# Value projection computed transposed with a per-partition bias, then turned into the attention layout by DMA transposes, with buffers and semaphores rearranged

A Trainium2 kernel in raw Bass for eight cores, reviewed for correctness before it was run.

## The reference

~~~python
import numpy as np
import jax
import jax.numpy as jnp
def _softmax(x, axis=-1):
    return jax.nn.softmax(x, axis=axis)
def _gelu(x):
    return jax.nn.gelu(x, approximate=True)
def _silu(x):
    return jax.nn.silu(x)
def _sigmoid(x):
    return jax.nn.sigmoid(x)
def _layernorm(x, axis=-1, eps=1e-5):
    m = jnp.mean(x, axis=axis, keepdims=True)
    v = jnp.var(x, axis=axis, keepdims=True)
    return (x - m) / jnp.sqrt(v + eps)
def _scatter_add(tgt, idx, src, axis=0):
    return tgt.at[idx].add(src)
def _segment_sum(src, seg, n):
    return jax.ops.segment_sum(src, seg, n)
kernel_name = 'mk_seq_postln_d1_jaxref_2048_fbcebd'
def setup_inputs(seed: int = 0):
    np.random.seed(seed)
    _w = jnp.asarray
    def _L0_attn_setup():
        import jax, jax.numpy as jnp
        import numpy as np
        D_MODEL = 2048
        N_HEADS = 16
        HEAD_DIM = D_MODEL // N_HEADS
        NEG_BIG = -1e+30
        key = jax.random.key(seed)
        ks = jax.random.split(key, 9)
        B, T = (2, 2048)
        s_in = 1.0 / np.sqrt(D_MODEL)
        s_hd = 1.0 / np.sqrt(D_MODEL)
        return {'q_input': jax.random.normal(ks[0], (B, T, D_MODEL), dtype=jnp.float32), 'Wq': jax.random.normal(ks[1], (D_MODEL, D_MODEL), dtype=jnp.float32) * s_in, 'bq': jnp.zeros((D_MODEL,), dtype=jnp.float32), 'Wk': jax.random.normal(ks[2], (HEAD_DIM, D_MODEL), dtype=jnp.float32) * s_in, 'bk': jnp.zeros((HEAD_DIM,), dtype=jnp.float32), 'Wv': jax.random.normal(ks[3], (HEAD_DIM, D_MODEL), dtype=jnp.float32) * s_in, 'bv': jnp.zeros((HEAD_DIM,), dtype=jnp.float32), 'Wo': jax.random.normal(ks[4], (D_MODEL, D_MODEL), dtype=jnp.float32) * s_hd, 'bo': jnp.zeros((D_MODEL,), dtype=jnp.float32)}
    _L0_attn_in = _L0_attn_setup()
    def _L0_ffn_setup():
        import jax, jax.numpy as jnp
        import numpy as np
        B, S, D, H = (4, 2048, 2048, 8192)
        def fwht(x):
            orig_shape = x.shape
            n = orig_shape[-1]
            x = x.reshape(-1, n)
            h = 1
            while h < n:
                xb = x.reshape(-1, n // (2 * h), 2, h)
                a = xb[:, :, 0, :]
                b = xb[:, :, 1, :]
                x = jnp.stack([a + b, a - b], axis=2).reshape(-1, n)
                h *= 2
            scale = jnp.asarray(1.0 / np.sqrt(n), dtype=x.dtype)
            return (x * scale).reshape(orig_shape)
        key = jax.random.key(seed)
        kx, k1, k2, k3 = jax.random.split(key, 4)
        x = jax.random.normal(kx, (B, S, D), dtype=jnp.float32)
        W1 = jax.random.normal(k1, (H, D), dtype=jnp.float32) * (1.0 / np.sqrt(D))
        W2 = jax.random.normal(k2, (D, H), dtype=jnp.float32) * (1.0 / np.sqrt(H))
        W3 = jax.random.normal(k3, (H, D), dtype=jnp.float32) * (1.0 / np.sqrt(D))
        return {'x': x, 'W1': W1, 'W2': W2, 'W3': W3}
    _L0_ffn_in = _L0_ffn_setup()
    _d = {
        "L0_attn_q_input": _L0_attn_in["q_input"],
        "L0_attn_Wq": _L0_attn_in["Wq"],
        "L0_attn_bq": _L0_attn_in["bq"],
        "L0_attn_Wk": _L0_attn_in["Wk"],
        "L0_attn_bk": _L0_attn_in["bk"],
        "L0_attn_Wv": _L0_attn_in["Wv"],
        "L0_attn_bv": _L0_attn_in["bv"],
        "L0_attn_Wo": _L0_attn_in["Wo"],
        "L0_attn_bo": _L0_attn_in["bo"],
        "L0_ffn_W1": _L0_ffn_in["W1"],
        "L0_ffn_W2": _L0_ffn_in["W2"],
        "L0_ffn_W3": _L0_ffn_in["W3"],
    }
    _x0 = _d["L0_attn_q_input"]
    _d["L0_attn_q_input"] = jax.random.normal(jax.random.fold_in(jax.random.key(seed), 1), (2, 4096, 2048), dtype=_x0.dtype)
    del _x0
    return _d
def reference(L0_attn_q_input, L0_attn_Wq, L0_attn_bq, L0_attn_Wk, L0_attn_bk, L0_attn_Wv, L0_attn_bv, L0_attn_Wo, L0_attn_bo, L0_ffn_W1, L0_ffn_W2, L0_ffn_W3):
    def _L0_attn_ref(q_input, Wq, bq, Wk, bk, Wv, bv, Wo, bo):
        import jax, jax.numpy as jnp
        import numpy as np
        D_MODEL = 2048
        N_HEADS = 16
        HEAD_DIM = D_MODEL // N_HEADS
        NEG_BIG = -1e+30
        B, T, _ = q_input.shape
        scale = 1.0 / np.sqrt(HEAD_DIM)
        q = (q_input @ Wq.T + bq).reshape(B, T, N_HEADS, HEAD_DIM).transpose(0, 2, 1, 3)
        k = q_input @ Wk.T + bk
        v = q_input @ Wv.T + bv
        pos = jnp.arange(T)
        mask = pos[None, :] < pos[:, None]
        scores = jnp.einsum('bhtd,bsd->bhts', q, k) * scale
        scores = jnp.where(mask[None, None, :, :], scores, NEG_BIG)
        attn = jax.nn.softmax(scores, axis=-1)
        row_valid = jnp.any(mask, axis=-1)
        attn = attn * row_valid[None, None, :, None].astype(attn.dtype)
        out = jnp.einsum('bhts,bsd->bhtd', attn, v)
        out = out.transpose(0, 2, 1, 3).reshape(B, T, D_MODEL)
        out = out @ Wo.T + bo
        return out
    def _L0_ffn_ref(x, W1, W2, W3):
        import jax, jax.numpy as jnp
        import numpy as np
        B, S, D, H = (4, 2048, 2048, 8192)
        def fwht(x):
            orig_shape = x.shape
            n = orig_shape[-1]
            x = x.reshape(-1, n)
            h = 1
            while h < n:
                xb = x.reshape(-1, n // (2 * h), 2, h)
                a = xb[:, :, 0, :]
                b = xb[:, :, 1, :]
                x = jnp.stack([a + b, a - b], axis=2).reshape(-1, n)
                h *= 2
            scale = jnp.asarray(1.0 / np.sqrt(n), dtype=x.dtype)
            return (x * scale).reshape(orig_shape)
        up_gate = jnp.einsum('bsd,hd->bsh', x, W1)
        up_lin = jnp.einsum('bsd,hd->bsh', x, W3)
        hidden = jax.nn.silu(up_gate) * up_lin
        hidden = fwht(hidden)
        out = jnp.einsum('bsh,dh->bsd', hidden, W2)
        return out
    x = L0_attn_q_input
    x = _layernorm(x + _L0_attn_ref(x, L0_attn_Wq, L0_attn_bq, L0_attn_Wk, L0_attn_bk, L0_attn_Wv, L0_attn_bv, L0_attn_Wo, L0_attn_bo), axis=-1)
    x = _layernorm(x + _L0_ffn_ref(x, L0_ffn_W1, L0_ffn_W2, L0_ffn_W3), axis=-1)
    return x
~~~

## The kernel before

This version passed the check below.

Parts that the change does not touch are left out, as marked.

~~~python
import contextlib
import numpy as np
import ml_dtypes
import concourse.bass as bass
import concourse.mybir as mybir
from concourse.alu_op_type import AluOpType as ALU
from concourse.bass_utils import run_bass_kernel_spmd
F32 = mybir.dt.float32
BF16 = mybir.dt.bfloat16
U8 = mybir.dt.uint8
I32 = mybir.dt.int32
AF = mybir.ActivationFunctionType
AX = mybir.AxisListType
B, T, D, HN, HD, HF = 2, 4096, 2048, 16, 128, 8192
DC = D // 128
J = 8
NG = 4
SC = float(1.0 / np.sqrt(128.0))
FW = float(1.0 / np.sqrt(8192.0))
EPS_LN = 1.0e-5
SUM_LOW = float(np.float32(1e-20).view(np.int32))
SUM_HIGH = float(np.float32(1e20).view(np.int32))
def build_program():
    nc = bass.Bass("TRN2", target_bir_lowering=False)
    XBT = nc.dram_tensor("XBT", [D, T], BF16, kind="ExternalInput")
    XW = nc.dram_tensor("XW", [128, DC * 1536], BF16, kind="ExternalInput")
    XOWN = nc.dram_tensor("XOWN", [1024, D], F32, kind="ExternalInput")
    WQH = nc.dram_tensor("WQH", [12, 128, DC * 128], BF16, kind="ExternalInput")
    WKS = nc.dram_tensor("WKS", [128, DC * 128], BF16, kind="ExternalInput")
    WVS = nc.dram_tensor("WVS", [128, DC * 128], BF16, kind="ExternalInput")
    WOS = nc.dram_tensor("WOS", [4, 128, 16 * 512], BF16, kind="ExternalInput")
    W1S = nc.dram_tensor("W1S", [64, 128, DC * 128], BF16, kind="ExternalInput")
    W3S = nc.dram_tensor("W3S", [64, 128, DC * 128], BF16, kind="ExternalInput")
    W2S = nc.dram_tensor("W2S", [4, 32, 128, 1024], BF16, kind="ExternalInput")
    BQC = nc.dram_tensor("BQC", [128, 16], F32, kind="ExternalInput")
    BKC = nc.dram_tensor("BKC", [128, 1], F32, kind="ExternalInput")
    BVR = nc.dram_tensor("BVR", [128, 128], F32, kind="ExternalInput")
    BOR = nc.dram_tensor("BOR", [128, D], F32, kind="ExternalInput")
    CONSTI = nc.dram_tensor("CONSTI", [128, 256], BF16, kind="ExternalInput")
    MASKI = nc.dram_tensor("MASKI", [128, 128], BF16, kind="ExternalInput")
    EPSI = nc.dram_tensor("EPSI", [128, 2], F32, kind="ExternalInput")
    OUT = nc.dram_tensor("OUT", [J, 128, D], F32, kind="ExternalOutput")
    X1D = nc.dram_tensor("X1D", [J, 128, D], F32)
    stack = contextlib.ExitStack()
    with stack:
        ent = stack.enter_context
        def sem(name):
            return ent(nc.semaphore(name))
        GA = ent(nc.sbuf_tensor("GA", [128, 209920], U8))
        CB = ent(nc.sbuf_tensor("CB", [128, 256], BF16))
        BQ = ent(nc.sbuf_tensor("BQ", [128, 16], F32))
        BK = ent(nc.sbuf_tensor("BK", [128, 1], F32))
        BVB = ent(nc.sbuf_tensor("BVB", [128, 128], F32))
        RS = ent(nc.sbuf_tensor("RS", [128, 136], F32))
        BAD = ent(nc.sbuf_tensor("BAD", [128, 4], F32))
        BADB = ent(nc.sbuf_tensor("BADB", [128, 2], BF16))
        FLAG = ent(nc.sbuf_tensor("FLAG", [128, 1], I32))
        LNS = ent(nc.sbuf_tensor("LNS", [128, 256], F32))
        EPSB = ent(nc.sbuf_tensor("EPSB", [128, 2], F32))
        PS = ent(nc.psum_tensor("PS", [128, 4096], F32))
        pb = [PS[:, i * 512:i * 512 + 512] for i in range(8)]
        dCB = sem("dCB")
        dMask = sem("dMask")
        dBQ = sem("dBQ")
        dEPS = sem("dEPS")
        dBK = sem("dBK")
        dBV = sem("dBV")
        dBO = sem("dBO")
        dWK = sem("dWK")
        dWV = sem("dWV")
        dXW = [sem("dXW%d" % i) for i in range(16)]
        dWQH = [sem("dWQH%d" % i) for i in range(6)]
        dXTB = [sem("dXTB%d" % i) for i in range(3)]
        dR = [sem("dR%d" % i) for i in range(8)]
        dWO = [sem("dWO%d" % i) for i in range(4)]
        dAT = [sem("dAT%d" % i) for i in range(2)]
        dX1T = sem("dX1T")
        dW1 = [sem("dW1%d" % i) for i in range(3)]
        dW3 = [sem("dW3%d" % i) for i in range(3)]
        dX1W = sem("dX1W")
# ... lines 81 to 96 left out
        vQ = sem("vQ")
        vV = sem("vV")
        vWarm = sem("vWarm")
        vInit = sem("vInit")
# ... lines 101 to 138 left out
        vSet = sem("vSet")
        zStopped = sem("zStopped")
        zCleared = sem("zCleared")
        block = ent(nc.Block())
        GB = GA.bitcast(BF16)
        GF = GA.bitcast(F32)
        def vb(off, n):
            return GB[:, off // 2: off // 2 + n]
        def vf(off, n):
            return GF[:, off // 4: off // 4 + n]
        O_R = 0
        O_WO = 65536
        O_B = 131072
        O_C = 163840
        O_KT = 163840
        O_VP = 172032
        O_MASK = 180736
        O_PB = 181248
        O_AN = 191488
        O_SAFE = 193536
        O_BO = 197632
        O_XTM = 205824
        O_XTB = 0
        O_WK = 49152
        O_WQ = 57344
        O_XW = 81920
        R = vf(O_R, J * D)
        kT = vb(O_KT, 4096)
        VW = 136
        vP = vb(O_VP, 32 * VW)
        vP3 = vP.rearrange("p (s x) -> p s x", x=VW)
        maskP = vb(O_MASK, 128)
        NP = 10
        pbuf = [vb(O_PB + i * 1024, 512) for i in range(NP)]
        attn = [vb(O_AN + i * 1024, 512) for i in range(2)]
        bo = vf(O_BO, 2048)
        x1tm = vb(O_XTM, 2048)
        q5 = vb(O_B, DC * 1024).rearrange("p (k g x h) -> p k g x h", k=J, g=NG, h=4)
        q4r = vb(O_B, DC * 1024).rearrange("p (k g x) -> p k g x", k=J, g=NG)
        x1T4 = vb(O_B, DC * 1024).rearrange("p (k c x) -> p k c x", k=J, c=DC)
        woB = [vb(O_WO + i * 16384, 8192) for i in range(4)]
        wkB = vb(O_WK, 2048)
        wvB = vb(O_WK + 4096, 2048)
        xtb = [vb(O_XTB + i * 16384, 8192) for i in (1, 2, 0)]
        wqh = [vb(O_WQ + i * 4096, 2048) for i in range(6)]
        xw3 = vb(O_XW, DC * 1536).rearrange("p (c x) -> p c x", c=DC)
        w1b = [vb(O_C + i * 4096, 2048) for i in range(3)]
        w3b = [vb(O_C + 12288 + i * 4096, 2048) for i in range(3)]
        O_SIL = O_C + 24576
# ... lines 188 to 191 left out
        O_SPARE = O_SIL + 14336
# ... lines 193 to 198 left out
        O_HID = [(O_WO, O_R), (O_WO + 32768, O_R + 32768)]
# ... lines 200 to 203 left out
        def diff_off(i, th):
            if i > 0:
                return O_HID[th][1] + (i - 1) * 2048
            return O_SPARE if th == 0 else O_HID[0][1] + 15 * 2048
        def out_tile(m_at, th):
            i, r = m_at // 4, m_at % 4
            return (sum_off(i, th) if r < 2 else diff_off(i, th)) + r % 2 * 1024
        O_X1 = [O_B + k * 8192 for k in range(4)] + [O_WO + k * 8192 for k in range(4)]
        x1 = [vf(o, 2048) for o in O_X1]
        maskA = vb(O_SAFE, 128)
        negm = vb(O_SAFE + 256, 512)
        ones32 = vb(O_SAFE + 1280, 128)
        split = vb(O_SAFE + 1536, 128).rearrange("p (j i) -> p j i", j=4)
        maxima = vf(O_SAFE + 1792, 32).rearrange("p (j b) -> p j b", j=4)
        rest = vf(O_SAFE + 1920, 4)
        IDN = CB[:, 0:128]
        H128 = CB[:, 128:256]
        NU = J * NG
# ... lines 222 to 224 left out
        NT = len(tiles)
        def score_bank(n):
            return (0, 1, 7)[n % 3]
        def p_tile(n):
            return pbuf[n % NP]
        def quarter_of(k, it):
            return max(0, it - 4 * k)
# ... lines 232 to 235 left out
        NL = 12
# ... lines 237 to 240 left out
        def use_of(n):
            t, th = units[n]
            return t if t < 64 - NL or th == 0 else t + NL
        def last_unit(use):
            return max(n for n in range(128) if use_of(n) == use)
        def g_bank(n):
            return (2, 4, 0, 6)[n % 4]
        LAG = 3
        UT = 2 * NG
        def turn_after(u):
            return n_exp(*divmod(u + 1, NG)) + (3, 4, 5, 5, 5, 5, 5, 5)[u]
        def kv_at(blk, v, i, safe):
            if safe:
                return -1
            t = 1 + 10 * (blk - 6) + 5 * v
            return t + (4 * i // 64 if v else 4 * i // 16)
        def o_from(k):
            return 26 + 78 * k
        def o_at(k, i):
            if k < J - 2:
                return o_from(k) + 70 * i // 64 + 2 * (i // 16)
            return o_from(k) + 74 * i // 32 + 2 * (i // 16) if i < 32 else NT
        def o_bank(k, oc):
            if k < J - 2:
                return 6
            return (6, 6, 6, 0)[oc] if k == J - 2 else (1, 7, 6, 0)[oc]
        def rstd_at(k):
            return o_from(k) + 78
# ... lines 269 to 273 left out
        def load_at(nn):
            k, g, it = tiles[nn]
            if k == 2 and it == 4:
                return 2 + g
            return 6 + g if k == 3 and g < 2 and it == 9 else None
        def bo_at(nn):
            k, g, it = tiles[nn]
            if k in (1, 2) and it == 1:
                return 4 * (k - 1) + g
            if k in (3, 4) and it in (1, 3, 5, 7) and 4 * (k - 3) + g < 6:
                return 8 + 4 * (4 * (k - 3) + g) + it // 2
            return None
        def q_bank(h):
            return 2 * h if h < 4 else 2 * (h % 2)
        def k_bank(blk):
            return 6 if blk >= 6 else 4 + 2 * (blk % 2)
        def v_bank(blk):
            return 6 if blk >= 6 else 5 + 2 * (blk % 2)
        def row_stats(k):
            return LNS[:, k * 32:k * 32 + 32]
        def d_bank(ps_, tt):
            return (0, 1, 6, 7)[tt] if ps_ % 2 else 2 + tt
        ACOLS = 640
        def pieces(k):
            return [(640, 2048)] if k < 7 else [(640, 1344), (1344, 2048)]
        def heads(t):
            return t.rearrange("p (h x) -> p h x", h=4)
        def tensor_program(e, safe):
            def mm(out, lhsT, rhs, start, stop, tp=None):
                if tp is None:
                    return e.matmul(out, lhsT, rhs, start=start, stop=stop,
# ... lines 305 to 307 left out
            def q_mm(h, c, w):
                for th in range(2):
                    m = mm(pb[q_bank(h) + th][:], w, xw3[:, c, th * 512:th * 512 + 512],
                           c == 0, c == DC - 1)
                if c == DC - 1:
                    m.then_inc(tQ, 1)
            def q_head(h):
                e.wait_ge(dWQH[(h - 4) % 6], 16 * ((h - 4) // 6 + 1))
                e.wait_ge(sQ, h - 3 if h < 6 else h - 1)
                e.wait_ge(vQ, h - 3 if h < 6 else h - 1)
                for c in range(DC):
                    q_mm(h, c, wqh[(h - 4) % 6][:, c * 128:c * 128 + 128])
            def k_mm(blk, c):
                m = mm(pb[k_bank(blk)][:], wkB[:, c * 128:c * 128 + 128],
                       xtb[blk % 3][:, c * 512:c * 512 + 512], c == 0, c == DC - 1)
                if c == DC - 1:
                    m.then_inc(tK, 1)
            def v_mm(blk, i):
                kt, c = i // 16, i % 16
                m = mm(pb[v_bank(blk)][:, kt * 128:kt * 128 + 128],
                       xtb[blk % 3][:, c * 512 + kt * 128:c * 512 + kt * 128 + 128],
                       wvB[:, c * 128:c * 128 + 128], c == 0, c == DC - 1)
                if i == 63:
                    m.then_inc(tV, 1)
            def kv_block(blk):
                if blk == 0:
                    e.wait_ge(dWK, 16)
                    e.wait_ge(dWV, 16)
                    e.wait_ge(sQ, 4)
                    e.wait_ge(vQ, 4)
                elif blk >= 2:
                    e.wait_ge(sK, blk - 1)
                    e.wait_ge(vV, blk - 1)
                e.wait_ge(dXTB[blk % 3], 16 * (blk // 3 + 1))
                for c in range(DC):
                    k_mm(blk, c)
                for i in range(64):
                    v_mm(blk, i)
            e.wait_ge(vWarm, 1)
            for i in range(6):
                mm(pb[0][:], pbuf[0][:, 0:128], pbuf[0], True, True)
            for c in range(DC - 2):
                e.wait_ge(dXW[c], 16)
                for h in range(4):
                    q_mm(h, c, xw3[:, c, 1024 + h * 128:1024 + h * 128 + 128])
            e.wait_ge(dXW[DC - 2], 16)
            e.wait_ge(dXW[DC - 1], 16)
            for h in range(4):
                for c in (DC - 2, DC - 1):
                    q_mm(h, c, xw3[:, c, 1024 + h * 128:1024 + h * 128 + 128])
            for h in (4, 5, 6):
# ... lines 359 to 367 left out
            def turn(u):
                e.wait_ge(vAN, u + 1)
                for j in range(4):
                    m = mm(pb[av_bank(u)][:, j * 128:j * 128 + 128],
                           attn[u % 2][:, j * 128:j * 128 + 128], IDN, True, True)
                m.then_inc(tAT, 1)
            def av(k, g, it):
                u = k * NG + g
                nn = n_exp(k, g) + it
                if it == 0 and u >= 2:
                    e.wait_ge(vAT if u - 2 < UT else vAN, u - 1)
                if it == 0 and g == 0:
                    e.wait_ge(vV, k + 1)
                q0 = quarter_of(k, it)
                if it < 4 * k:
                    e.wait_ge(sE, nn + 1)
                else:
                    e.wait_ge(pMask, n_diag(k, g, it))
                for j in range(q0, 4):
                    o = av_bank(u) * 512 + j * 256
                    m = mm(PS[:, o:o + 129], p_tile(nn)[:, j * 128:j * 128 + 128],
                           vP3[:, it, 0:129], it == 0 and j % 2 == 0, it == 4 * k + j)
                m.then_inc(tAV, 1)
            def o_mm(k, i):
                oc, h = i // 16, i % 16
                c = 4 * k + oc
                if i == 0 and k < 2:
                    e.wait_ge(vAT, NG * (k + 1))
                elif i == 0:
                    e.wait_ge(dAT[0], 32 * (k - 1))
                    e.wait_ge(dAT[1], 32 * (k - 1))
                if h == 0 and k == 0:
                    e.wait_ge(dWO[oc], 16)
                if h == 0 and c == 0:
                    e.wait_ge(vV, 8)
                elif h == 0 and c < 27:
                    e.wait_ge(vO, c)
                elif h == 0 and c < 30:
                    e.wait_ge(sE, NT)
                elif h == 0:
                    e.wait_ge(vO, c - 3)
                m = mm(pb[o_bank(k, oc)][:], q5[:, k, h // 4, :, h % 4],
                       woB[oc][:, h * 512:h * 512 + 512], h == 0, h == HN - 1)
                if h == HN - 1:
                    m.then_inc(tO, 1)
            def beside(nn):
                for blk in (6, 7):
                    for c in range(16):
                        if kv_at(blk, 0, c, safe) == nn:
                            if c == 0:
                                e.wait_ge(dXTB[blk % 3], 48)
                                if blk == 6:
                                    e.wait_ge(sK, 6)
                                else:
                                    e.wait_ge(vV, 7)
                            k_mm(blk, c)
                    for i in range(64):
                        if kv_at(blk, 1, i, safe) == nn:
                            if i == 0:
                                e.wait_ge(sK, blk + 1)
                            v_mm(blk, i)
                for k in range(J - 1):
                    for i in range(64):
                        if o_at(k, i) == nn:
                            o_mm(k, i)
            n_max = 0
            def maxima_of(k, g):
# ... lines 435 to 437 left out
                for j in range(4):
                    q = q4r[:, k, g, j * 128:j * 128 + 128]
                    for b in range(k + 1):
                        if n_max > 0:
                            e.wait_ge(vM, n_max)
                        if u > 0 and j == 0 and b == 0:
                            e.wait_ge(vSh, u)
                        m = mm(pb[bank][:], q, kT[:, b * 512:b * 512 + 512], True, b < k)
                        if b == k:
                            m = mm(pb[bank][:, j * 128:j * 128 + 128], maskA, IDN, False, True)
                        m.then_inc(tM, 1)
                        n_max += 1
                e.wait_ge(vSplit, u + 1)
                for j in range(4):
                    m = mm(pb[bank][0:32, j * 128:j * 128 + 128], split[:, j, :], IDN, True, True)
                m.then_inc(tSh, 1)
                e.wait_ge(vSh, u + 1)
            e.wait_ge(dCB, 16)
            e.wait_ge(vInit, 1)
            e.wait_ge(sQ, 16)
            e.wait_ge(vQ, 16)
            if safe:
                beside(-1)
                e.wait_ge(vSet, 1)
            for k in range(J):
                for g in range(NG):
                    u = k * NG + g
                    for it in range(4 * (k + 1)):
                        nn = n_exp(k, g) + it
                        if g == 0 and it == 0:
                            e.wait_ge(sK, k + 1)
                        if nn == 2:
                            e.wait_ge(vV, 6)
                        if nn >= 3:
                            e.wait_ge(sE, nn - 2)
                        if safe and it == 0:
                            maxima_of(k, g)
                        c0 = 128 * quarter_of(k, it)
                        m = mm(pb[score_bank(nn)][:, c0:512], kT[:, it * 128:it * 128 + 128],
                               q4r[:, k, g, c0:512], True, not safe)
                        if safe:
# ... lines 479 to 500 left out
            def h128(n):
                e.wait_ge(vHM, n + 1)
                mm(pb[g_bank(n)][:], H128, hbuf[n % 2], True, True).then_inc(tH, 1)
            for n in range(128):
                if n == 0:
# ... lines 506 to 520 left out
            def down(ps_, i, tt):
                if (ps_, tt) == (7, 3):
                    down_part(ps_, i, tt, 0, 256, pb[7][:, 0:256])
                    down_part(ps_, i, tt, 256, 512, pb[2][:, 0:256])
                else:
                    down_part(ps_, i, tt, 0, 512, pb[d_bank(ps_, tt)][:])
            def down_part(ps_, i, tt, c0, c1, out):
                th, pair = ps_ // 4, 32 * ps_ + i // 2
                if ps_ % 4 == 0 and tt == 0 and i % 4 == 0:
                    e.wait_ge(vLast, 16 * th + i // 4 + 1)
                e.wait_ge(dW2[pair % NW2], 16 * (pair // NW2 + 1))
                if i == 0 and ps_ > 1:
                    e.wait_ge(vD, 4 * (ps_ - 2) + tt + 1 if c0 == 0 else 25)
                d = mm(out, vb(out_tile(i, th) + tt * 256, 128),
                       w2b[pair % NW2][:, i % 2 * 512 + c0:i % 2 * 512 + c1], i == 0, i == 63)
                if c1 == 512 and tt == 3 and i % 2 == 1:
                    d.then_inc(tW2, 1)
                elif i == 63:
# ... lines 539 to 541 left out
            for ps_ in range(8):
                last = 24 if ps_ == 7 else 4
                if ps_ == 1:
                    e.wait_ge(sHid, 128)
                if ps_ == 4 and not safe:
                    e.wait_ge(vFlag, 1)
                for i in range(64 - last):
                    for tt in range(4):
                        down(ps_, i, tt)
                    if ps_ == 0 and i == 7:
                        h128(127)
                    if ps_ == 3 and i == 32 and not safe:
                        e.wait_ge(vBad, 6)
                        e.wait_ge(vD, 12)
                        mm(pb[2][:, 0:1], H128, BADB[:, 0:1], True, True).then_inc(tBad, 1)
                for tt in range(4 if ps_ < 7 else 3):
                    for i in range(64 - last, 64):
                        down(ps_, i, tt)
            for i in range(64 - last, 64):
                down_part(7, i, 3, 0, 256, pb[7][:, 0:256])
            for i in range(64 - last, 64):
                down_part(7, i, 3, 256, 512, pb[2][:, 0:256])
            if not safe:
                with e.If(is_bad(e)):
                    restart(e)
                    tensor_program(e, True)
        def vector_program(e, safe):
            e.memset(vf(O_PB, 256), 0.0).then_inc(vWarm, 1)
            e.memset(vP3[:, :, 128:129], 1.0).then_inc(vInit, 1)
            def q_out(h):
                e.wait_ge(tQ, h + 1)
                e.tensor_scalar_add(q5[:, 4:8, h // 4, :, h % 4], heads(pb[q_bank(h) + 1]),
                                    BQ[:, h:h + 1]).then_inc(vQ, 1)
            def v_out(blk):
                e.wait_ge(tV, blk + 1)
                e.tensor_add(vP3[:, 4 * blk:4 * blk + 4, 0:128], heads(pb[v_bank(blk)]),
                             BVB[:].unsqueeze(1).to_broadcast([128, 4, 128])).then_inc(vV, 1)
            e.wait_ge(dBQ, 16)
            for h in range(7):
                q_out(h)
            e.wait_ge(dBV, 16)
            for blk in range(4):
                v_out(blk)
                q_out(7 + blk)
            q_out(11)
            v_out(4)
# ... lines 588 to 590 left out
            def divide(u):
# ... lines 592 to 601 left out
                elif u >= UT + 2:
                    e.wait_ge(dAT[u % 2], 16 * ((u - UT) // 2))
                e.tensor_mul(heads(attn[u % 2]), ps[:, :, 0:128],
                             rec.unsqueeze(2).to_broadcast([128, 4, 128])).then_inc(vAN, 1)
            def turned(u):
                k, g = u // NG, u % NG
# ... lines 608 to 619 left out
                    e.bn_aggr(st[:, 24:26], st[:, 0:24]).then_inc(vAggr, 1)
            def norm(k):
                st = row_stats(k)
                e.wait_ge(sRs, k + 1)
                e.wait_ge(dX1T, 16 * k)
                e.tensor_scalar(x1tm, R[:, k * 2048:k * 2048 + 2048], st[:, 24:25], st[:, 27:28],
                                op0=ALU.subtract, op1=ALU.mult).then_inc(vNM, 1)
            def beside(nn):
                for blk in (6, 7):
                    if kv_at(blk, 1, 63, safe) == nn:
                        v_out(blk)
                for k in range(J - 1):
                    for oc in range(4):
                        if o_at(k, 16 * oc + 15) == nn:
                            o_out(k, oc)
                    if k < J - 2 and norm_at(k) == nn:
                        norm(k)
            n_max = n_steps = 0
            def maxima_of(k, g):
# ... lines 639 to 641 left out
                for j in range(4):
                    for b in range(k + 1):
                        e.wait_ge(tM, n_max + 1)
                        w = 512 if b < k else 128 * j + 128
                        e.tensor_reduce(maxima[:, j, b:b + 1], pb[bank][:, 0:w], axis=AX.X,
                                        op=ALU.max).then_inc(vM, 1)
# ... lines 648 to 661 left out
                e.tensor_copy(negm[0:32, :], pb[bank][0:32, :]).then_inc(vSh, 1)
            if safe:
                for blk in (6, 7):
                    v_out(blk)
                e.wait_ge(dMask, 16)
                e.tensor_scalar(maskA, maskP, 1.0, 1e30, op0=ALU.subtract, op1=ALU.mult)
                e.memset(ones32, 1.0)
                e.memset(vb(O_SAFE + 1536, 128), 0.0)
                e.drain().then_inc(vSet, 1)
            for k in range(J):
                for g in range(NG):
                    u = k * NG + g
                    for it in range(4 * (k + 1)):
                        nn = n_exp(k, g) + it
                        if safe and it == 0:
                            maxima_of(k, g)
                        if it == LAG - 1 and u > 0:
                            divide(u - 1)
                        for ut in range(UT):
# ... lines 681 to 710 left out
            def eight(i, th, q):
# ... lines 712 to 714 left out
                X = bfX.rearrange("p (t x) -> p t x", t=8)
                Xp = bfX.rearrange("p (a b x) -> p a b x", a=2, b=2)
                Yp = bfY.rearrange("p (a b x) -> p a b x", a=2, b=2)
                Y = bfY.rearrange("p (t x) -> p t x", t=8)
# ... lines 719 to 731 left out
            def four(h, j, th):
                nonlocal done
                v = vb(O_HID[th][h], 16384).rearrange("p (a j x) -> p a j x", a=4, j=8)[:, :, j, :]
                X = bfX.rearrange("p (a x) -> p a x", a=4)
# ... lines 736 to 839 left out
            passes(0, 5)
            if safe:
                passes(5, 8)
            else:
                with e.If(is_bad(e)):
                    passes(5, 8)
# ... lines 846 to 849 left out
        def scalar_program(e, safe):
            def q_out(h):
                e.wait_ge(tQ, h + 1)
                e.activation(q5[:, 0:4, h // 4, :, h % 4], heads(pb[q_bank(h)]), AF.Identity,
                             bias=BQ[:, h:h + 1]).then_inc(sQ, 1)
            def k_out(blk):
# ... lines 856 to 858 left out
            e.wait_ge(vWarm, 1)
            e.activation(pbuf[1][:, 0:2], pbuf[0][:, 0:2], AF.Identity)
            e.wait_ge(dBQ, 16)
            for h in range(7):
# ... lines 863 to 880 left out
            e.wait_ge(dEPS, 16)
            if safe:
                k_out(6)
                k_out(7)
            for k in range(J):
                for g in range(NG):
                    u = k * NG + g
                    for it in range(4 * (k + 1)):
                        nn = n_exp(k, g) + it
                        c0 = 128 * quarter_of(k, it)
                        e.wait_ge(tQK, nn + 1)
                        if nn >= NP:
                            e.wait_ge(tAV, nn - NP + 1)
                        e.activation(p_tile(nn)[:, c0:512], pb[score_bank(nn)][:, c0:512], AF.Exp,
                                     scale=SC).then_inc(sE, 1)
                        for blk in (6, 7):
                            if kv_at(blk, 0, 15, safe) == nn:
                                k_out(blk)
                        for kn in range(J - 2):
                            if rstd_at(kn) == nn:
                                rstd(kn)
# ... lines 902 to 938 left out
            for k in range(4):
                normalise(k)
            if safe:
                last_half()
            else:
                with e.If(is_bad(e)):
                    last_half()
                    restart(e)
                    scalar_program(e, True)
                with e.Else():
                    last_half()
        def gpsimd_program(e, safe):
            e.wait_ge(dXW[8], 16)
            e.dma_start(BQ[:], BQC[:]).then_inc(dBQ, 16)
            e.dma_start(BK[:], BKC[:]).then_inc(dBK, 16)
            e.dma_start(BVB[:], BVR[:]).then_inc(dBV, 16)
            e.dma_start(maskP, MASKI[:]).then_inc(dMask, 16)
            e.dma_start(EPSB[:], EPSI[:]).then_inc(dEPS, 16)
            e.dma_start(CB[:], CONSTI[:]).then_inc(dCB, 16)
            e.wait_ge(dXW[12], 16)
            for h in range(4, 16):
                if h >= 7:
                    e.wait_ge(tQ, h - 3)
                e.dma_start(wqh[(h - 4) % 6], WQH[h - 4]).then_inc(dWQH[(h - 4) % 6], 16)
            e.dma_start(bo, BOR[:]).then_inc(dBO, 16)
            e.wait_ge(dBO, 16)
            def r_load(k):
# ... lines 966 to 996 left out
            for k in range(4, 8):
                e.dma_start(x1[k], X1D[k]).then_inc(dX1R, 16)
            if not safe:
                with e.If(is_bad(e)):
                    restart(e)
                    gpsimd_program(e, True)
        def sync_program(e, safe):
            for c in range(DC):
                e.dma_start(xw3[:, c, :], XW[:, c * 1536:c * 1536 + 1536]).then_inc(dXW[c], 16)
            e.dma_start(wkB, WKS[:]).then_inc(dWK, 16)
            e.dma_start(wvB, WVS[:]).then_inc(dWV, 16)
            for blk in range(8):
                if blk >= 3:
                    e.wait_ge(tV, blk - 2)
                src = XBT.rearrange("(c p) s -> p c s", p=128)[:, :, blk * 512:blk * 512 + 512]
                e.dma_start(xtb[blk % 3].rearrange("p (c s) -> p c s", c=16), src
                            ).then_inc(dXTB[blk % 3], 16)
            for u in range(UT, NU):
                e.wait_ge(vAN, u + 1)
                e.dma_start_transpose(q4r[:, u // NG, u % NG, :].rearrange("p (j x) -> p j x", j=4),
                                      attn[u % 2]).then_inc(dAT[u % 2], 16)
                for k in range(J - 2):
                    if n_exp(*divmod(u + 1, NG)) <= norm_at(k) < n_exp(*divmod(u + 2, NG)):
                        e.wait_ge(vNM, k + 1)
                        e.dma_start_transpose(x1T4[:, k], x1tm).then_inc(dX1T, 16)
            def w_load(use):
                e.dma_start(w1b[use % 3], W1S[wuse[use]]).then_inc(dW1[use % 3], 16)
# ... lines 1024 to 1061 left out
            def last_quarter():
# ... lines 1063 to 1067 left out
                e.wait_ge(dOUTR, 16 * 9)
            if safe:
                last_quarter()
            else:
                with e.If(is_bad(e)):
                    last_quarter()
                    restart(e)
                    sync_program(e, True)
                with e.Else():
                    last_quarter()
        def restart(e):
            e.drain().then_inc(zStopped, 1)
            if e is nc.gpsimd:
                e.wait_ge(zStopped, 5)
                e.sem_clear(range(dCB.num, zStopped.num))
                e.sem_inc(zCleared, 1)
            e.wait_ge(zCleared, 1)
        def is_bad(e):
            e.wait_ge(vFlag, 1)
            return e.value_load(FLAG[0:1, 0:1])
        def tensor(e):
            tensor_program(e, False)
        def vector(e):
            vector_program(e, False)
# ... lines 1092 to 1103 left out
def _host_inputs(inputs):
# ... lines 1105 to 1110 left out
    Wv = np.asarray(inputs["L0_attn_Wv"], f32)
    bv = np.asarray(inputs["L0_attn_bv"], f32)
    Wo = np.asarray(inputs["L0_attn_Wo"], f32)
    bo = np.asarray(inputs["L0_attn_bo"], f32)
# ... lines 1115 to 1117 left out
    C = np.ascontiguousarray
    bfc = ml_dtypes.bfloat16
    WQS = C(Wq[:512].reshape(512, 16, 128).transpose(2, 1, 0)).astype(bfc)
    WQH = C(Wq[512:].reshape(12, 128, 16, 128).transpose(0, 3, 2, 1)).reshape(12, 128, 2048).astype(bfc)
    WOS = C(Wo.reshape(4, 512, 16, 128).transpose(0, 3, 2, 1)).reshape(4, 128, 16 * 512).astype(bfc)
    WKS = C(Wk.reshape(128, 16, 128).transpose(2, 1, 0)).reshape(128, 16 * 128).astype(bfc)
    WVS = C(Wv.reshape(128, 16, 128).transpose(2, 1, 0)).reshape(128, 16 * 128).astype(bfc)
    W1S = C(W1.reshape(64, 128, 16, 128).transpose(0, 3, 2, 1)).reshape(64, 128, 2048).astype(bfc)
    W3S = C(W3.reshape(64, 128, 16, 128).transpose(0, 3, 2, 1)).reshape(64, 128, 2048).astype(bfc)
    m_of = [4 * (i // 8) + 2 * (i // 4 % 2) + i % 2 + 32 * (i // 2 % 2) for i in range(64)]
    W2S = C(W2.reshape(4, 512, 64, 128)[:, :, m_of].reshape(4, 512, 32, 2, 128)
            .transpose(0, 2, 4, 3, 1)).reshape(4, 32, 128, 1024).astype(bfc)
    BQCa = C(bq.reshape(16, 128).T)
    BKCa = C(bk.reshape(128, 1))
    BVRa = C(np.broadcast_to(bv, (128, 128)))
    BORa = C(np.broadcast_to(bo, (128, D)))
    bf = ml_dtypes.bfloat16
    CONST = np.zeros((128, 256), dtype=bf)
    CONST[:, 0:128] = np.eye(128, dtype=bf)
    def hadamard(n):
        M = np.array([[1.0]], dtype=np.float32)
        while M.shape[0] < n:
            M = np.block([[M, M], [M, -M]])
        return M
# ... lines 1142 to 1145 left out
    for core in range(8):
        b, r = core // 4, core % 4
        xb = x[b]
        xbT = C(xb.T).astype(bfc)
        xown = C(xb.reshape(8, 4, 4, 32, D)[:, :, r].reshape(1024, D))
        xTown = C(xown.reshape(1024, 16, 128).transpose(2, 1, 0)).astype(bfc)
        XWa = C(np.concatenate([xTown, WQS], axis=2)).reshape(128, 16 * 1536)
        sp = np.arange(128)[:, None]
        tp = np.arange(32)[None, :]
        maskP = np.repeat(np.where(sp >= r * 32 + tp, 0.0, 1.0).astype(bfc), 4, axis=1)
        eps = EPSIv.copy()
        eps[0:4, 0] = 1.0 if r == 0 else 0.0
        in_maps.append({
            "XBT": xbT, "XW": XWa, "XOWN": xown,
            "WQH": WQH, "WKS": WKS, "WVS": WVS, "WOS": WOS,
            "W1S": W1S, "W3S": W3S, "W2S": W2S,
            "BQC": BQCa, "BKC": BKCa, "BVR": BVRa, "BOR": BORa,
            "CONSTI": CONST, "MASKI": maskP,
            "EPSI": eps,
        })
    return in_maps
def kernel(**inputs):
    in_maps = _host_inputs(inputs)
    nc = build_program()
    res = run_bass_kernel_spmd(nc, in_maps, core_ids=list(range(8)))
    out = np.empty((B, T, D), dtype=np.float32)
    for core in range(8):
        b, r = core // 4, core % 4
        o = np.asarray(res.results[core]["OUT"])
        out[b].reshape(8, 4, 4, 32, D)[:, :, r] = o.reshape(8, 4, 32, D)
    return out
~~~

## The change

The value projection now keeps `wvB` stationary and streams 512 positions of `xtb`, as the key projection does, so each block takes 16 wide matmuls instead of 64 narrow ones. The result has the head dimension on partitions, so the bias becomes one per-partition scalar and the broadcast bias tile goes away. The sync queue turns each 128x512 block into `vP3` by DMA transpose, and the rows of `vP3` widen to 144 elements so that each destination starts on 32 bytes. The staging tiles borrow idle P buffers and the unused tail of the safe-mode area.

~~~diff
--- before.py
+++ after.py
@@ -33,9 +33,9 @@
     W3S = nc.dram_tensor("W3S", [64, 128, DC * 128], BF16, kind="ExternalInput")
     W2S = nc.dram_tensor("W2S", [4, 32, 128, 1024], BF16, kind="ExternalInput")
     BQC = nc.dram_tensor("BQC", [128, 16], F32, kind="ExternalInput")
     BKC = nc.dram_tensor("BKC", [128, 1], F32, kind="ExternalInput")
-    BVR = nc.dram_tensor("BVR", [128, 128], F32, kind="ExternalInput")
+    BVC = nc.dram_tensor("BVC", [128, 1], F32, kind="ExternalInput")
     BOR = nc.dram_tensor("BOR", [128, D], F32, kind="ExternalInput")
     CONSTI = nc.dram_tensor("CONSTI", [128, 256], BF16, kind="ExternalInput")
     MASKI = nc.dram_tensor("MASKI", [128, 128], BF16, kind="ExternalInput")
     EPSI = nc.dram_tensor("EPSI", [128, 2], F32, kind="ExternalInput")
@@ -45,13 +45,13 @@
     with stack:
         ent = stack.enter_context
         def sem(name):
             return ent(nc.semaphore(name))
-        GA = ent(nc.sbuf_tensor("GA", [128, 209920], U8))
+        GA = ent(nc.sbuf_tensor("GA", [128, 210432], U8))
         CB = ent(nc.sbuf_tensor("CB", [128, 256], BF16))
         BQ = ent(nc.sbuf_tensor("BQ", [128, 16], F32))
         BK = ent(nc.sbuf_tensor("BK", [128, 1], F32))
-        BVB = ent(nc.sbuf_tensor("BVB", [128, 128], F32))
+        BV = ent(nc.sbuf_tensor("BV", [128, 1], F32))
         RS = ent(nc.sbuf_tensor("RS", [128, 136], F32))
         BAD = ent(nc.sbuf_tensor("BAD", [128, 4], F32))
         BADB = ent(nc.sbuf_tensor("BADB", [128, 2], BF16))
         FLAG = ent(nc.sbuf_tensor("FLAG", [128, 1], I32))
@@ -67,8 +67,9 @@
         dBV = sem("dBV")
         dBO = sem("dBO")
         dWK = sem("dWK")
         dWV = sem("dWV")
+        dVT = [sem("dVT%d" % i) for i in range(2)]
         dXW = [sem("dXW%d" % i) for i in range(16)]
         dWQH = [sem("dWQH%d" % i) for i in range(6)]
         dXTB = [sem("dXTB%d" % i) for i in range(3)]
         dR = [sem("dR%d" % i) for i in range(8)]
@@ -151,26 +152,27 @@
         O_B = 131072
         O_C = 163840
         O_KT = 163840
         O_VP = 172032
-        O_MASK = 180736
-        O_PB = 181248
-        O_AN = 191488
-        O_SAFE = 193536
-        O_BO = 197632
-        O_XTM = 205824
+        O_MASK = 181248
+        O_PB = 181760
+        O_AN = 192000
+        O_SAFE = 194048
+        O_BO = 198144
+        O_XTM = 206336
         O_XTB = 0
         O_WK = 49152
         O_WQ = 57344
         O_XW = 81920
         R = vf(O_R, J * D)
         kT = vb(O_KT, 4096)
-        VW = 136
+        VW = 144
         vP = vb(O_VP, 32 * VW)
         vP3 = vP.rearrange("p (s x) -> p s x", x=VW)
         maskP = vb(O_MASK, 128)
         NP = 10
         pbuf = [vb(O_PB + i * 1024, 512) for i in range(NP)]
+        vT = [pbuf[2 + i] for i in range(5)] + [vb(O_SAFE + 2048 + i * 1024, 512) for i in (0, 1, 0)]
         attn = [vb(O_AN + i * 1024, 512) for i in range(2)]
         bo = vf(O_BO, 2048)
         x1tm = vb(O_XTM, 2048)
         q5 = vb(O_B, DC * 1024).rearrange("p (k g x h) -> p k g x h", k=J, g=NG, h=4)
@@ -252,9 +254,9 @@
         def kv_at(blk, v, i, safe):
             if safe:
                 return -1
             t = 1 + 10 * (blk - 6) + 5 * v
-            return t + (4 * i // 64 if v else 4 * i // 16)
+            return t + 4 * i // 16
         def o_from(k):
             return 26 + 78 * k
         def o_at(k, i):
             if k < J - 2:
@@ -321,14 +323,12 @@
                 m = mm(pb[k_bank(blk)][:], wkB[:, c * 128:c * 128 + 128],
                        xtb[blk % 3][:, c * 512:c * 512 + 512], c == 0, c == DC - 1)
                 if c == DC - 1:
                     m.then_inc(tK, 1)
-            def v_mm(blk, i):
-                kt, c = i // 16, i % 16
-                m = mm(pb[v_bank(blk)][:, kt * 128:kt * 128 + 128],
-                       xtb[blk % 3][:, c * 512 + kt * 128:c * 512 + kt * 128 + 128],
-                       wvB[:, c * 128:c * 128 + 128], c == 0, c == DC - 1)
-                if i == 63:
+            def v_mm(blk, c):
+                m = mm(pb[v_bank(blk)][:], wvB[:, c * 128:c * 128 + 128],
+                       xtb[blk % 3][:, c * 512:c * 512 + 512], c == 0, c == DC - 1)
+                if c == DC - 1:
                     m.then_inc(tV, 1)
             def kv_block(blk):
                 if blk == 0:
                     e.wait_ge(dWK, 16)
@@ -340,10 +340,10 @@
                     e.wait_ge(vV, blk - 1)
                 e.wait_ge(dXTB[blk % 3], 16 * (blk // 3 + 1))
                 for c in range(DC):
                     k_mm(blk, c)
-                for i in range(64):
-                    v_mm(blk, i)
+                for c in range(DC):
+                    v_mm(blk, c)
             e.wait_ge(vWarm, 1)
             for i in range(6):
                 mm(pb[0][:], pbuf[0][:, 0:128], pbuf[0], True, True)
             for c in range(DC - 2):
@@ -375,10 +375,10 @@
                 u = k * NG + g
                 nn = n_exp(k, g) + it
                 if it == 0 and u >= 2:
                     e.wait_ge(vAT if u - 2 < UT else vAN, u - 1)
-                if it == 0 and g == 0:
-                    e.wait_ge(vV, k + 1)
+                if it == 0 and g == 0 and k in (0, 5):
+                    e.wait_ge(dVT[k // 5], 16 * (5 if k == 0 else 3))
                 q0 = quarter_of(k, it)
                 if it < 4 * k:
                     e.wait_ge(sE, nn + 1)
                 else:
@@ -420,9 +420,9 @@
                                     e.wait_ge(sK, 6)
                                 else:
                                     e.wait_ge(vV, 7)
                             k_mm(blk, c)
-                    for i in range(64):
+                    for i in range(16):
                         if kv_at(blk, 1, i, safe) == nn:
                             if i == 0:
                                 e.wait_ge(sK, blk + 1)
                             v_mm(blk, i)
@@ -573,10 +573,11 @@
                 e.tensor_scalar_add(q5[:, 4:8, h // 4, :, h % 4], heads(pb[q_bank(h) + 1]),
                                     BQ[:, h:h + 1]).then_inc(vQ, 1)
             def v_out(blk):
                 e.wait_ge(tV, blk + 1)
-                e.tensor_add(vP3[:, 4 * blk:4 * blk + 4, 0:128], heads(pb[v_bank(blk)]),
-                             BVB[:].unsqueeze(1).to_broadcast([128, 4, 128])).then_inc(vV, 1)
+                if blk == 7:
+                    e.wait_ge(dVT[1], 16)
+                e.tensor_scalar_add(vT[blk], pb[v_bank(blk)][:], BV[:]).then_inc(vV, 1)
             e.wait_ge(dBQ, 16)
             for h in range(7):
                 q_out(h)
             e.wait_ge(dBV, 16)
@@ -625,9 +626,9 @@
                 e.tensor_scalar(x1tm, R[:, k * 2048:k * 2048 + 2048], st[:, 24:25], st[:, 27:28],
                                 op0=ALU.subtract, op1=ALU.mult).then_inc(vNM, 1)
             def beside(nn):
                 for blk in (6, 7):
-                    if kv_at(blk, 1, 63, safe) == nn:
+                    if kv_at(blk, 1, 15, safe) == nn:
                         v_out(blk)
                 for k in range(J - 1):
                     for oc in range(4):
                         if o_at(k, 16 * oc + 15) == nn:
@@ -888,8 +889,10 @@
                     for it in range(4 * (k + 1)):
                         nn = n_exp(k, g) + it
                         c0 = 128 * quarter_of(k, it)
                         e.wait_ge(tQK, nn + 1)
+                        if nn == 2:
+                            e.wait_ge(dVT[0], 16 * 5)
                         if nn >= NP:
                             e.wait_ge(tAV, nn - NP + 1)
                         e.activation(p_tile(nn)[:, c0:512], pb[score_bank(nn)][:, c0:512], AF.Exp,
                                      scale=SC).then_inc(sE, 1)
@@ -950,9 +953,9 @@
         def gpsimd_program(e, safe):
             e.wait_ge(dXW[8], 16)
             e.dma_start(BQ[:], BQC[:]).then_inc(dBQ, 16)
             e.dma_start(BK[:], BKC[:]).then_inc(dBK, 16)
-            e.dma_start(BVB[:], BVR[:]).then_inc(dBV, 16)
+            e.dma_start(BV[:], BVC[:]).then_inc(dBV, 16)
             e.dma_start(maskP, MASKI[:]).then_inc(dMask, 16)
             e.dma_start(EPSB[:], EPSI[:]).then_inc(dEPS, 16)
             e.dma_start(CB[:], CONSTI[:]).then_inc(dCB, 16)
             e.wait_ge(dXW[12], 16)
@@ -1004,14 +1007,24 @@
             for c in range(DC):
                 e.dma_start(xw3[:, c, :], XW[:, c * 1536:c * 1536 + 1536]).then_inc(dXW[c], 16)
             e.dma_start(wkB, WKS[:]).then_inc(dWK, 16)
             e.dma_start(wvB, WVS[:]).then_inc(dWV, 16)
+            def turn_values(blk):
+                e.wait_ge(vV, blk + 1)
+                if blk == 7:
+                    e.wait_ge(dVT[1], 32)
+                e.dma_start_transpose(vP3[:, 4 * blk:4 * blk + 4, 0:128], vT[blk]
+                                      ).then_inc(dVT[blk // 5], 16)
             for blk in range(8):
                 if blk >= 3:
                     e.wait_ge(tV, blk - 2)
                 src = XBT.rearrange("(c p) s -> p c s", p=128)[:, :, blk * 512:blk * 512 + 512]
                 e.dma_start(xtb[blk % 3].rearrange("p (c s) -> p c s", c=16), src
                             ).then_inc(dXTB[blk % 3], 16)
+                if blk >= 3:
+                    turn_values(blk - 3)
+            for blk in (5, 6, 7):
+                turn_values(blk)
             for u in range(UT, NU):
                 e.wait_ge(vAN, u + 1)
                 e.dma_start_transpose(q4r[:, u // NG, u % NG, :].rearrange("p (j x) -> p j x", j=4),
                                       attn[u % 2]).then_inc(dAT[u % 2], 16)
@@ -1078,8 +1091,9 @@
         def restart(e):
             e.drain().then_inc(zStopped, 1)
             if e is nc.gpsimd:
                 e.wait_ge(zStopped, 5)
+                e.dma_reset(range(dCB.num, zStopped.num))
                 e.sem_clear(range(dCB.num, zStopped.num))
                 e.sem_inc(zCleared, 1)
             e.wait_ge(zCleared, 1)
         def is_bad(e):
@@ -1128,9 +1142,9 @@
     W2S = C(W2.reshape(4, 512, 64, 128)[:, :, m_of].reshape(4, 512, 32, 2, 128)
             .transpose(0, 2, 4, 3, 1)).reshape(4, 32, 128, 1024).astype(bfc)
     BQCa = C(bq.reshape(16, 128).T)
     BKCa = C(bk.reshape(128, 1))
-    BVRa = C(np.broadcast_to(bv, (128, 128)))
+    BVCa = C(bv.reshape(128, 1))
     BORa = C(np.broadcast_to(bo, (128, D)))
     bf = ml_dtypes.bfloat16
     CONST = np.zeros((128, 256), dtype=bf)
     CONST[:, 0:128] = np.eye(128, dtype=bf)
@@ -1158,9 +1172,9 @@
         in_maps.append({
             "XBT": xbT, "XW": XWa, "XOWN": xown,
             "WQH": WQH, "WKS": WKS, "WVS": WVS, "WOS": WOS,
             "W1S": W1S, "W3S": W3S, "W2S": W2S,
-            "BQC": BQCa, "BKC": BKCa, "BVR": BVRa, "BOR": BORa,
+            "BQC": BQCa, "BKC": BKCa, "BVC": BVCa, "BOR": BORa,
             "CONSTI": CONST, "MASKI": maskP,
             "EPSI": eps,
         })
     return in_maps
~~~

## The check

The check is the build for the chip, then a run in the instruction-level simulator with its race detector on. The run must end, and the outputs must be finite and agree with the reference within bounds. The ways it can end:

A. it passes
B. a data race: two accesses to the same memory (SBUF, PSUM or DRAM) that nothing orders, a PSUM bank conflict among them
C. a semaphore race: a wait that different increments can meet, or an increment or clear that is not ordered with a wait and can change what the wait sees
D. deadlock or hang: instructions wait on each other for ever, whether the build finds the cycle, the simulator stops, or the run times out
E. NaN or inf turns up in an output or on the way
F. wrong values: finite, but they differ from the reference by more than the check allows
G. a read of memory that was never written or still holds another tile's data, or an access out of bounds
H. the build refuses the kernel: no space, an operand or instruction that the hardware rules do not allow, or a check of the builder such as low-precision accumulation
I. the chip stops the program with an error

## The review, before the run

**Layout and space.** `vP` takes 32·144·2 = 9216 bytes, from 172032 to 181248, which is `O_MASK`. P buffers end at 192000, `attn` at 194048, the safe area at 198144, `bo` at 206336 and `x1tm` at 210432, the new size of `GA`. GA grows by 512 bytes and the bias tile shrinks from 512 bytes to 4. The tensors sum to 212616 bytes against about 212992 usable, so they fit. Safe-mode data ends at `O_SAFE + 1936`, below the staging at `O_SAFE + 2048`.

**Transpose shape.** `vT[blk]` is [head dim, 512 positions]. The destination `[128, 4, 128]` receives position p of subtile j in row p, the same form as the existing `q4r` transpose. The row step is 288 bytes = 9·32, so the 32-byte rule holds. Column 128 keeps the ones and is not written. All transposes issue from SP, so there is one crossbar stream.

**PSUM.** `v_mm` is one accumulation group over a whole bank. Bank reuse still goes through `sK` and `vV`. For blocks 6 and 7 in bank 6, the `sK` and `vV` waits alternate correctly. `kv_at(blk, 1, 15)` gives 9 and 19, as the old index 63 did.

**Staging for blocks 0–4 (`pbuf[2..6]`).** Vector writes them and SP reads them after `vV >= blk+1`. Scalar overwrites them from tile 2, after `e.wait_ge(dVT[0], 16 * 5)`. Five transposes give 80, so the wait asks for the total and is unambiguous. PE waits for the same 80 at k=0, which covers the blocks needed through k=4. At k=5 it waits for 48 on `dVT[1]`, again the total.

**Progress.** Turns 0–4 need only `vV` 1–5, all produced before attention. The loads of blocks 6 and 7 sit behind turns 2 and 3, which are also early. Turns 6 and 7 follow tiles 9 and 19. The first later `q4r` transpose is for u=8, whose tiles start at 48. No cycle appears.

**Staging for blocks 5–7 (least trust).** `vT[7]` reuses the bytes of `vT[5]`. Vector guards this with `if blk == 7: e.wait_ge(dVT[1], 16)`. Turns 5, 6 and 7 all increment `dVT[1]` by 16.

Turn 6 issues after `e.wait_ge(vV, 7)`, which vector posts from `v_out(6)`, before it reaches the wait in `v_out(7)`. Turn 6 does not wait for turn 5. The only SP wait on this semaphore is `e.wait_ge(dVT[1], 32)` before turn 7. No other engine waits on `dVT[1]` before turn 6 either: PE and scalar wait on `dVT[0]`, and PE first looks at `dVT[1]` at k=5.

So two increments of 16 are unordered, and a wait for 16 stands between them. Turn 6, or a mixture of both turns' engine completions, can meet it while turn 5 still reads `vT[5]`. The Trainium skill's page "DMA: Bandwidth & Descriptors" says completion on one issuing engine is not FIFO, and that two DMAs in flight on one semaphore make such a wait unsafe.

The visible older code avoids this. `dXW` has one semaphore per load, and `divide` waits on `dAT[u % 2]` before the next transpose on that semaphore can issue. In simulated time turn 5 probably finishes well before tile 9, so values would be right, but the ordering is not established. A wait for 16 before turn 6 would close it.

**Other.** `dVT` lies inside the cleared semaphore range. The new `dma_reset` is on the restart path, which good inputs do not take. The 512-byte shift against fixed FFN offsets moves `pbuf[6]` across `O_SIL`. The FFN load waits are not shown; waits for the end of attention would cover it. Numerics are unchanged: fp32 sum plus bias, rounded once to bf16.

Chances: A 31%, B 7%, C 51%, D 2%, E 1%, F 2%, G 1%, H 4%, I 1%.

Forecast: C

## The result

The version failed with a semaphore race.

~~~text
SemaphoreRace: DVE (I-31306) waits for semaphore $110 dVT1 >= 16, which can be met by SP (I-43586) (incremented it to 16) and also by SP (I-43588) (incremented it to 32): on hardware the wait may pass after either.
~~~

## The repair

A later version passed the same check. Against the failing version:

~~~diff
--- before.py
+++ after.py
@@ -62,19 +62,19 @@
         dCB = sem("dCB")
         dMask = sem("dMask")
         dBQ = sem("dBQ")
         dEPS = sem("dEPS")
         dBK = sem("dBK")
         dBV = sem("dBV")
         dBO = sem("dBO")
         dWK = sem("dWK")
         dWV = sem("dWV")
-        dVT = [sem("dVT%d" % i) for i in range(2)]
+        dVT = [sem("dVT%d" % i) for i in range(4)]
         dXW = [sem("dXW%d" % i) for i in range(16)]
         dWQH = [sem("dWQH%d" % i) for i in range(6)]
         dXTB = [sem("dXTB%d" % i) for i in range(3)]
         dR = [sem("dR%d" % i) for i in range(8)]
         dWO = [sem("dWO%d" % i) for i in range(4)]
         dAT = [sem("dAT%d" % i) for i in range(2)]
         dX1T = sem("dX1T")
         dW1 = [sem("dW1%d" % i) for i in range(3)]
         dW3 = [sem("dW3%d" % i) for i in range(3)]
@@ -371,19 +371,23 @@
                     m = mm(pb[av_bank(u)][:, j * 128:j * 128 + 128],
                            attn[u % 2][:, j * 128:j * 128 + 128], IDN, True, True)
                 m.then_inc(tAT, 1)
             def av(k, g, it):
                 u = k * NG + g
                 nn = n_exp(k, g) + it
                 if it == 0 and u >= 2:
                     e.wait_ge(vAT if u - 2 < UT else vAN, u - 1)
                 if it == 0 and g == 0 and k in (0, 5):
-                    e.wait_ge(dVT[k // 5], 16 * (5 if k == 0 else 3))
+                    if k == 0:
+                        e.wait_ge(dVT[0], 16 * 5)
+                    else:
+                        for blk in (5, 6, 7):
+                            e.wait_ge(dVT[blk - 4], 16)
                 q0 = quarter_of(k, it)
                 if it < 4 * k:
                     e.wait_ge(sE, nn + 1)
                 else:
                     e.wait_ge(pMask, n_diag(k, g, it))
                 for j in range(q0, 4):
                     o = av_bank(u) * 512 + j * 256
                     m = mm(PS[:, o:o + 129], p_tile(nn)[:, j * 128:j * 128 + 128],
                            vP3[:, it, 0:129], it == 0 and j % 2 == 0, it == 4 * k + j)
@@ -1004,22 +1008,20 @@
                     restart(e)
                     gpsimd_program(e, True)
         def sync_program(e, safe):
             for c in range(DC):
                 e.dma_start(xw3[:, c, :], XW[:, c * 1536:c * 1536 + 1536]).then_inc(dXW[c], 16)
             e.dma_start(wkB, WKS[:]).then_inc(dWK, 16)
             e.dma_start(wvB, WVS[:]).then_inc(dWV, 16)
             def turn_values(blk):
                 e.wait_ge(vV, blk + 1)
-                if blk == 7:
-                    e.wait_ge(dVT[1], 32)
                 e.dma_start_transpose(vP3[:, 4 * blk:4 * blk + 4, 0:128], vT[blk]
-                                      ).then_inc(dVT[blk // 5], 16)
+                                      ).then_inc(dVT[max(0, blk - 4)], 16)
             for blk in range(8):
                 if blk >= 3:
                     e.wait_ge(tV, blk - 2)
                 src = XBT.rearrange("(c p) s -> p c s", p=128)[:, :, blk * 512:blk * 512 + 512]
                 e.dma_start(xtb[blk % 3].rearrange("p (c s) -> p c s", c=16), src
                             ).then_inc(dXTB[blk % 3], 16)
                 if blk >= 3:
                     turn_values(blk - 3)
             for blk in (5, 6, 7):
~~~

## Which parts matter

Each of these was run through the same check:

- only the part of the repair at lines 71 to 71 (from `dVT = [sem("dVT%d" % i) for i in range(2)]`) of the failing version: failed with a semaphore race, as before
- only the part of the repair at lines 380 to 380 (from `e.wait_ge(dVT[k // 5], 16 * (5 if k == 0 else 3))`) of the failing version: was refused by the build ("IndexError: list index out of range /   line 1116, in build_program: block.tensor(tensor) /   line 1107, in tensor: tensor_program(e, False)")
- only the part of the repair at lines 1013 to 1016 (from `if blk == 7:`) of the failing version: was refused by the build ("IndexError: list index out of range /   line 1114, in build_program: block.sync(sync) /   line 1109, in sync: sync_program(e, False)")
- the repair without its part at lines 71 to 71 (from `dVT = [sem("dVT%d" % i) for i in range(2)]`) of the failing version: was refused by the build ("IndexError: list index out of range /   line 1114, in build_program: block.tensor(tensor) /   line 1105, in tensor: tensor_program(e, False)")
- the repair without its part at lines 380 to 380 (from `e.wait_ge(dVT[k // 5], 16 * (5 if k == 0 else 3))`) of the failing version: deadlocked ("DeadlockException: Deadlock detected! / simulate(): machine quiescent with 5 timeline(s) still parked — deadlock: /   core 0 I-2732: parked on SemWait { wait: SyncWait { sync_type: semaphore, id: 110, ant_name: Some("dVT1"), wait_mode: sem_ge_imm, wait_value: Some(48), wait_reg: None }, receive_overhead_ns: 12 }")
- the repair without its part at lines 1013 to 1016 (from `if blk == 7:`) of the failing version: failed with a semaphore race, as before

## Why

**The fault.** `vT` gives blocks 5 and 7 the same staging bytes, through the index list `(0, 1, 0)`. Before the Vector engine writes block 7 there, it must know that the transpose of block 5 has finished reading. `v_out` guards this with `if blk == 7:` and `e.wait_ge(dVT[1], 16)`.

`turn_values` posts on `dVT[blk // 5]`, and 5 // 5, 6 // 5 and 7 // 5 are all 1. Turns 5, 6 and 7 therefore each add 16 to `dVT[1]`. In SP's program order they are its first, second and third increments, taking it to 16, 32 and 48.

Turn 5 issues after `vV >= 6`. Turn 6 issues after `e.wait_ge(vV, blk + 1)`, that is `vV >= 7`, which `v_out(6)` posts. `v_out(6)` comes before `v_out(7)` in the Vector program, so turn 6 may issue before the Vector engine reaches its wait.

Nothing makes turn 6 wait for turn 5. The one wait of SP on this semaphore, `e.wait_ge(dVT[1], 32)`, stands before turn 7. A count of 16 can thus come from either transpose, and the tool names exactly these two increments, "to 16" and "to 32".

Turn 7 is absent from the message because it needs `vV >= 8`. `v_out(7)` posts that after the wait has passed.

The other waits on `dVT` ask for all that can have been posted by then. `dVT[0]` is awaited at 80 after five increments, the Tensor engine awaits `dVT[1]` at 48 after three, and SP's wait for 32 stands before the third is issued.

**The repair.** Increments move to `dVT[max(0, blk - 4)]`, so blocks 0 to 4 keep `dVT[0]` and blocks 5, 6 and 7 get one semaphore each. The Vector wait is unchanged in text, but only turn 5 can now meet it. That is a cure: a count of 16 now means that the read of block 5's staging has completed.

The other edits follow from the split:

- The list grows to four. Alone, this still races; without it, the build stops with an IndexError.
- The Tensor engine at k = 5 waits for each of three semaphores at 16. Without this part the run deadlocks. With the changed `turn_values`, turn 5 is the only poster of `dVT[1]`, leaving it at 16. The Tensor wait in `av` still asks for 48, as in the parked wait on `dVT1` with value 48. No instruction can supply the rest.
- SP's wait for 32 goes, since `dVT[1]` never passes 16.

Without the change to `turn_values` the race returns "as before", even with the other two parts. That part holds the cure, and it needs the other two in order to build and to run.

The wider `vP` rows, the moved offsets, the wide value matmuls, the scalar bias and `dma_reset` all stay in the passing version and have no part in this fault.

**Not settled.** No run shows whether turn 5 was really still in flight when the simulated wait passed, or whether any value came out wrong. A wait for 16 on SP before turn 6 was not run.

## On a chip

It could do harm. The Trainium skill's page "DMA: Bandwidth & Descriptors" reports, from trn2, that two DMAs in flight on one semaphore can let a wait pass before the earlier one has landed; here `v_out(7)` could then overwrite `vT[5]` while turn 5 still reads it, putting wrong values into `vP3`. The code leaves several score tiles between the turns on the main path, so the harm may be rare; nothing shown measures it.

## The review in hindsight

The review forecast the right case and the right place. The deciding step was to list every poster of the semaphore behind the reuse guard: "Turns 5, 6 and 7 all increment `dVT[1]` by 16." It then asked what holds turn 6 back, found only `vV >= 7`, and noted that `v_out(6)` posts this before the guarded wait. It also checked that no other wait ordered the two turns, which the tool's message confirms.

One statement went beyond what was checked: "A wait for 16 before turn 6 would close it." By the code such a wait would make a count of 16 mean that turn 5 is complete, which is sound reasoning for the data. Whether the checker accepts it was not run. The repair gave each of these transposes its own semaphore instead.

The waits for 80 on `dVT[0]`, which it called unambiguous, keep their count in the passing version. The Tensor wait for 48 on `dVT[1]`, which it also called a total, was replaced there because the semaphore was split.

## What to carry to other kernels

When several DMAs post on one semaphore, list all of them beside each wait, and ask for any wait below the final total whether a later DMA can already have been issued. If it can, and nothing made it wait until the earlier ones had finished, the count does not say which transfer finished; give each in-flight transfer its own semaphore, or wait for the earlier transfer before the later one can issue. Issuing DMAs in order from one engine does not order their completions, as the skill's DMA page states. When one semaphore is split, every wait that counted the old total must be split too, or it may wait for ever.
